# A change to a kernel

A Trainium2 kernel in raw Bass for eight cores. Each change is traced through the code before it is run; then its result is given, and at the end why.

## The inputs

The reference program's inputs, by name, type and shape, before any split over the cores:

~~~text
L0_attn_x: float32 [4, 4096, 1024]
L0_attn_w_down_q: float32 [512, 1024]
L0_attn_w_down_kv: float32 [512, 1024]
L0_attn_w_up_q: float32 [1024, 512]
L0_attn_w_up_k: float32 [1024, 512]
L0_attn_w_up_v: float32 [1024, 512]
L0_attn_w_out: float32 [1024, 1024]
L0_attn_ln_scale: float32 [1024]
L0_attn_ln_bias: float32 [1024]
L0_ffn_attention_mask: float32 [4, 1, 4096, 4096]
L0_ffn_position_ids: int32 [4, 4096]
L0_ffn_router_w: float32 [1024, 1]
L0_ffn_router_b: float32 [1]
L0_ffn_wq: float32 [1024, 1024]
L0_ffn_wk: float32 [1024, 1024]
L0_ffn_wv: float32 [1024, 1024]
L0_ffn_wo: float32 [1024, 1024]
L0_ffn_w1: float32 [1024, 4096]
L0_ffn_w2: float32 [4096, 1024]
L0_ffn_ln1: float32 [1024]
L0_ffn_ln2: float32 [1024]
~~~

## The kernel

This version passes the check below. Parts that the changes do not touch are left out, as marked.

~~~python
import numpy as np
import ml_dtypes
import concourse.bass as bass
import concourse.mybir as mybir
from concourse.bass_core_rust import IndirectOffsetOnAxis
F32 = mybir.dt.float32
BF16 = mybir.dt.bfloat16
I32 = mybir.dt.int32
AF = mybir.ActivationFunctionType
ALU = mybir.AluOpType
AXX = mybir.AxisListType.X
C0G = 0.7978845608028654
C1G = C0G * 0.044715
PI = 3.141592653589793
TWO_PI = 2.0 * PI
S, SQ, D, C, F = 4096, 2048, 1024, 512, 4096
NP = 8
NT = S // 128
NQT = SQ // 128
NBLK = S // 512
NQB = SQ // 512
DC, CC = D // 128, C // 128
KSEL, KC = 512, 511
NKC = S // 128
NU = NP * NQB
NS = NU * NKC
HEAD = NBLK - 2
RING = 8
QUADS = NKC // 4
PROJ_PACE = 5
BIG = float(2 * S)
SHUF = [i ^ 1 for i in range(32)]
def host_constants(perm):
# ... lines 34 to 46 left out
    return {
# ... lines 48 to 59 left out
        "c_iota": np.tile(np.arange(KSEL, dtype=np.float32), (128, 1)),
    }
CONST_SPECS = [
# ... lines 63 to 68 left out
    def __init__(self):
        self.n = {}
        self.k = 0
        self.last = None
    def up(self, sem):
        self.n[sem.name] = self.n.get(sem.name, 0) + 1
        self.k += 1
        self.last = (sem, self.n[sem.name])
        return sem, 1
class Side:
    def __init__(self, head, ffn, proj, outp):
        self.head = head
        self.ffn, self.proj, self.outp = ffn, proj, outp
        self.pair, self.due, self.done = 0, [], -1
        self.left = {p: proj(p) for p in range(1, NP)}
        self.open = set(range(1, NP))
        self.ffn_open, self.spare = True, 0
        self.now, self.turns = 0, 0
        self.steps = self.run()
    def may(self):
        return self.turns * PROJ_PACE <= self.now % (NQB * NKC)
    def fill(self):
        if self.spare:
            self.spare -= 1
            return
        yield from self.units()
        p, n = self.pair + 1, 0
        if p in self.open and self.may():
            self.turns += 1
            for end in self.left[p]:
                n += 1
                yield
                if end:
                    break
            else:
                self.open.discard(p)
        if n:
            self.spare = n - 1
        else:
            yield
    def units(self):
        while self.due:
            u = self.due.pop(0)
            if u == NU - NQB:
                for _ in self.ffn:
                    yield
                self.ffn_open = False
            if u >= NU - NQB:
                yield from self.outp(u - (NU - NQB))
            self.done = u
    def run(self):
        for _ in self.head:
            yield
        while True:
            yield from self.units()
            ran = False
            for end in self.ffn:
                ran = True
                if end is None:
                    yield from self.fill()
                    continue
                yield
                if end:
                    break
            else:
                self.ffn_open = False
            for _ in range(1):
                yield from self.units()
                p = self.pair + 1
                if p in self.open and self.may():
                    self.turns += 1
                    for end in self.left[p]:
                        ran = True
                        yield
                        if end:
                            break
                    else:
                        self.open.discard(p)
            if not ran:
                yield
    def step(self, i):
        self.now = i
        u, kc = divmod(i, NKC)
        if kc == (20 if u == NU - NQB + 1 else 12) and u > 0:
            self.due.append(u - 1)
        next(self.steps)
        if i % (NQB * NKC) == NQB * NKC - 1:
            while self.pair + 1 in self.open:
                next(self.steps)
            self.pair += 1
            self.turns = 0
    def finish(self):
        self.due.append(NU - 1)
        while self.done < NU - 1:
            next(self.steps)
GATHER_STEPS = 16
MASK_STEPS = 24
POS_STEPS = 4
FINAL_STEPS = 29
BASE_AT = (15, 26)
BASE_OUT = (22, 31)
QUOT_AT = (5, 6, 8, 9, 11, 12)
X1_STEPS = 14
RMS_STEPS = 12
BASES = 2 * NQT
THR = 32
ROUNDS = 7
ROUND_STEPS = 8
NCONST = 4
NLATE = 8
SEMS = (
    "a_bh a_bt a_c a_ex a_fex a_fl a_h a_ht a_own a_r a_r1 a_rm a_sin a_th a_un a_zt dA0 dA1 dA2 dA3 dBS dBX "
    "dC dL1 dL2 dMA0 dMA1 dMK dMT0 dMT1 dMT2 dO0 dO1 dOT0 dOT1 dPB dPC dPS dPW dRB dRW dSG0 dSG1 dST dSTW dTB dUA "
    "dUB dUK0 dUK1 dW10 dW11 dW12 dW13 dW20 dW21 dWD dWQ dCL dWO dWS0 dWS1 dX0 dX1 dX2 dX3 dX4 "
    "dX5 dXB dXS0 dXS1 dY0 dY1 dY2 dY3 dZS dZX0 dZX1 dZX2 dZX3 g_nb g_own g_vt p_al p_av p_c p_oh p_sc p_tp p_turn "
    "p_vb v_b v_b2 v_bs v_dig v_fo v_fr v_g v_gw v_hn v_idx v_mt v_mv v_nh v_oh v_ot v_own v_pr "
    "v_rm v_rope v_sc v_st v_tab v_tk v_turn v_u v_vb v_w v_wa v_y v_z ").split()
def build_program():
    nc = bass.Bass("TRN2", target_bir_lowering=False, dynamic_dma_scratch_size=8192)
    def ein(name, shape, dt=F32):
        return nc.dram_tensor(name, shape, dt, kind="ExternalInput").ap()
    def eout(name, shape, dt=F32):
        return nc.dram_tensor(name, shape, dt, kind="ExternalOutput").ap()
    x_in = ein("x", [S, D])
    m_in = ein("m", [4 * S, S // 4])
    pos_in = ein("pos", [128, NT], I32)
    wdq_t = ein("wdq_t", [D, C]); wdkv_t = ein("wdkv_t", [D, C])
    wuq_t = ein("wuq_t", [C, D]); wuk_t = ein("wuk_t", [C, D]); wuv_t = ein("wuv_t", [C, D])
    wo_t = ein("wo_t", [D, D])
    g2_in = ein("g2", [128, DC]); b2_in = ein("b2", [128, DC])
    rw_in = ein("rw", [D]); rb_in = ein("rb", [1])
    fwq = ein("fwq", [D, D]); fwk = ein("fwk", [D, D]); fwv = ein("fwv", [D, D]); fwo = ein("fwo", [D, D])
    fw1 = ein("fw1", [D, F]); fw2 = ein("fw2", [F, D])
    ln1_in = ein("ln1", [D]); ln2_in = ein("ln2", [D])
    cst = {nm: ein(nm, sh, dt) for nm, sh, dt in CONST_SPECS}
    y_out = eout("y", [SQ, D])
    o_scr = eout("o_scr", [NP, 128, SQ], BF16)
    sg_scr = eout("sg_scr", [SQ, D])
    a_scr = eout("a_scr", [SQ, D])
    st_scr = eout("st_scr", [S, 8])
    pos_scr = eout("pos_scr", [KSEL])
    mt_scr = eout("mt_scr", [S, KSEL])
    wuq_b = eout("wuq_b", [C, D], BF16); wuk_b = eout("wuk_b", [C, D], BF16); wuv_b = eout("wuv_b", [C, D], BF16)
    wo_b = eout("wo_b", [D, D], BF16)
    def sb(name, shape, dt):
        return nc.alloc_sbuf_tensor(name, shape, dt).ap()
    ckv = sb("ckv", [128, CC, S], BF16)
    cq = sb("cq", [128, CC, SQ], BF16)
    ctab = sb("ctab", [128, S], BF16)
    stab = sb("stab", [128, S], BF16)
    kt = sb("kt", [128, 2, S], BF16)
    vt = sb("vt", [128, 2, NKC, 192], BF16)
    qt = sb("qt", [128, 2, SQ], BF16)
    pt = sb("pt", [128, RING, 1024], BF16)
    r_q = sb("r_q", [128, 512], BF16)
    r_s = sb("r_s", [128, 512], BF16)
    osa = sb("osa", [128, 512], F32)
    osb = sb("osb", [128, 512], F32)
    den = sb("den", [128, 512], F32)
    dinv = sb("dinv", [128, 16], F32)
    dswp = sb("dswp", [128, 16], F32)
    bx = sb("bx", [128, 512], F32)
    bs = sb("bs", [128, 512], F32)
    rln, r12, nmr, w_pm = (den[:, NT * k:NT * k + NT] for k in range(4))
    bn = den[:, 128:152].rearrange("p (a c) -> p a c", a=2)
    tok, pos = osb[:, 0:NT].bitcast(I32), osb[:, NT:2 * NT].bitcast(I32)
    bxo = bx.bitcast(BF16)[:, 0:512]
    ots = sb("ots", [128, 512], BF16)
    wk = sb("wk", [128, 2, CC, 128], BF16)
    wq = sb("wq", [128, 2, CC, 128], BF16)
    wv = sb("wv", [128, 2, CC, 128], BF16)
    idbf = sb("idbf", [128, 128], BF16)
    upper = sb("upper", [128, 128], BF16)
    ones = sb("ones", [128, 128], BF16)
    kpad = sb("kpad", [128, 64], BF16)
    before = sb("before", [32, 32], BF16)
    small = sb("small", [128, 7], F32)
    g2c = sb("g2c", [128, DC], F32)
    b2c = sb("b2c", [128, DC], F32)
    b2bf = sb("b2bf", [128, DC], BF16)
    vb = sb("vb", [128, 2 * CC], F32)
    rbc = sb("rbc", [128, 1], F32)
    mv = sb("mv", [128, NT, 2], F32)
    w_all = sb("w_all", [128, NT], F32)
    r1 = sb("r1", [128, NT], F32)
    r13 = sb("r13", [128, NT], F32)
    r1h = sb("r1h", [128, NT], F32)
    nmh = sb("nmh", [128, NT], F32)
    tk = sb("tk", [128, 16], F32)
    tokhl = sb("tokhl", [128, 2 * NT + 1], BF16)
    self_ = sb("self_", [128, 8], F32)
    padc = sb("padc", [128, 1], F32)
    selc = sb("selc", [128, 8], I32)
    selh = sb("selh", [128, 16], I32)
    stc = sb("stc", [128, 4, 8], F32)
    rm = sb("rm", [128, 4, 3], F32)
    FKB = 66
    FA = sb("FA", [128, FKB * 512], BF16)
    def fb(kb, n):
        return FA[:, int(kb * 512):int(kb * 512) + n]
    def ff(kb, n):
        return FA[:, int(kb * 512):int(kb * 512) + 2 * n].bitcast(F32)
    def fi(kb, n):
        return FA[:, int(kb * 512):int(kb * 512) + 2 * n].bitcast(I32)
    xb = [ff(kb, D) for kb in (0, 4, 8, 12, 56, 60)]
    hb_ = [fb(16 + 2 * j, D) for j in range(2)]
    ht = [fb(20 + 8 * j, DC * 512).rearrange("p (c t) -> p c t", c=DC) for j in range(2)]
# ... lines 276 to 330 left out
    PS = nc.alloc_psum_tensor("PS", [128, 2048], F32).ap()
    PA = nc.alloc_psum_tensor("PA", [128, 512], F32).ap()
    PB = nc.alloc_psum_tensor("PB", [128, 512], F32).ap()
    PG = nc.alloc_psum_tensor("PG", [128, 1024], F32).ap()
# ... lines 335 to 337 left out
    def s_bank(i):
        return PS[:, (i % 2) * 1024:(i % 2) * 1024 + 1024]
    def o_buf(u):
        return bxo if u > NU - NQB and u % 2 else ots
    def unit(u):
        return u // NQB, u % NQB
    sem = {n: nc.alloc_semaphore(n) for n in SEMS}
    TURN, ROPE, AT = {}, {}, {}
    def c_turns(b):
        return 0 if b < 0 else 4 * (b + 1) + 4 * min(b + 1, NQB)
    def downs(b, j):
        if b == 0:
            return ([(0, 0), (0, 1), (0, 2), (0, 3)], [], [(1, 0), (1, 1)], [(1, 2), (1, 3)])[j]
        return [(0, j), (1, j)] if b < NQB else [(0, j)]
    def tensor_prog(e):
        t = Count()
        ropes = [0]
        def bank(key=None):
            k = t.k
            if k >= 2:
                e.wait_ge(sem["v_turn"], k - 1)
            if key is not None:
                TURN[key] = k + 1
            return gb[k % 2]
        def rope_key(key):
            ropes[0] += 1
            ROPE[key] = ropes[0]
        def k_turn(p, tb):
            b = bank()
            rope_key(("k", p, tb))
            for cc in range(CC):
                m = e.matmul(b, wk[:, p % 2, cc, :], ckv[:, cc, tb * 512:(tb + 1) * 512], start=(cc == 0), stop=(cc == CC - 1))
                if cc == 1:
                    yield False
            m.then_inc(*t.up(sem["p_turn"]))
            yield True
        def q_turn(p, tb):
            b = bank()
            rope_key(("q", p, tb))
            for cc in range(CC):
                m = e.matmul(b, wq[:, p % 2, cc, :], cq[:, cc, tb * 512:(tb + 1) * 512], start=(cc == 0), stop=(cc == CC - 1))
                if cc == 1:
                    yield False
            m.then_inc(*t.up(sem["p_turn"]))
            yield True
        def v_turn(p, n):
            b = bank(("v", p, n))
            for h in range(4):
                tile = 4 * n + h
                for cc in range(CC):
                    m = e.matmul(b[:, h * 128:(h + 1) * 128], ckv[:, cc, tile * 128:(tile + 1) * 128], wv[:, p % 2, cc, :],
                                 start=(cc == 0), stop=(cc == CC - 1))
                if h == 1:
                    yield False
            m.then_inc(*t.up(sem["p_turn"]))
            yield True
        def proj(p):
            if p == 1:
                e.wait_ge(sem["dUB"], 48)
            else:
                e.wait_ge(sem[f"dUK{p % 2}"], 48 * (p // 2))
            for tb in range(NBLK):
                yield from k_turn(p, tb)
            for tb in range(NQB):
                yield from q_turn(p, tb)
            for n in range(NBLK):
                yield from v_turn(p, n)
        def outp(qb):
            e.wait_ge(sem["dWO"], 16)
            e.wait_ge(sem[f"dOT{qb % 2}"], 16 * (qb // 2 + 1))
            e.wait_ge(sem["v_ot"], NU - NQB + qb + 1)
            for c in range(4):
                for hb in range(2):
# ... lines 411 to 418 left out
        def ffn():
# ... lines 420 to 523 left out
            for fp in range(NP):
# ... lines 525 to 540 left out
                for kc in range(4):
                    e.wait_ge(sem["a_fex"], 4 * fp + kc + 1)
                    for h in range(2):
                        m = e.matmul(b[64 * h:64 * h + 64, :], fv[:, kc, fp * 128 + 64 * h:fp * 128 + 64 * h + 64], fp_[:, kc, h * 512:(h + 1) * 512],
# ... lines 545 to 548 left out
                yield True
                b = bank(("den", fp))
                for kc in range(4):
                    for h in range(2):
# ... lines 553 to 617 left out
        def head():
            for b2 in range(HEAD, NBLK):
                yield from k_turn(0, b2)
                yield from v_turn(0, b2)
        def transposes(it):
            e.wait_ge(sem["a_h"], it + 1)
            if it >= 2:
                e.wait_ge(sem["a_ht"], it - 1)
            if it == 0:
                e.wait_ge(sem["dC"], 16 * NCONST)
            for dc in range(DC):
                m = e.transpose(tpb[it % 2][:, dc * 128:(dc + 1) * 128], hb_[it % 2][:, dc * 128:(dc + 1) * 128], idbf)
            m.then_inc(sem["p_tp"], 1)
        def bias_products(row):
            e.wait_ge(sem["a_un"], row + 1)
            e.wait_ge(sem["v_b2"], 1)
            for cs in range(CC):
                for dc in range(DC):
                    m = e.matmul(gb[1][:, 4 * row + cs:4 * row + cs + 1], (ukv, uq)[row][:, dc, cs * 128:(cs + 1) * 128], b2bf[:, dc:dc + 1],
                                 start=(dc == 0), stop=(dc == DC - 1))
            m.then_inc(sem["p_vb"], 1)
        nc_ = 0
        for it in range(NT + 4):
# ... lines 641 to 646 left out
            if 0 <= b1 < NBLK:
                e.wait_ge(sem["a_ht"], 4 * (b1 + 1))
                for row, o in downs(b1, j):
                    if nc_ in (0, 4):
                        e.wait_ge(sem["v_gw"], 1 + nc_ // 4)
                    if nc_ >= 4:
                        e.wait_ge(sem["a_c"], nc_ - 3)
                    for dc in range(DC):
                        m = e.matmul(cb[nc_ % 4], (wdkv, wdq)[row][:, dc, o * 128:(o + 1) * 128], ht[b1 % 2][:, dc, :], start=(dc == 0), stop=(dc == DC - 1))
# ... lines 656 to 662 left out
            if 0 <= b2 < HEAD:
                e.wait_ge(sem["a_c"], c_turns(b2))
                if b2 + j == 0:
                    e.wait_ge(sem["dUA"], 48)
# ... lines 667 to 676 left out
        side = Side(head(), ffn(), proj, outp)
        e.wait_ge(sem["a_ht"], NT)
        e.wait_ge(sem["a_c"], c_turns(NBLK - 1))
        e.wait_ge(sem["g_vt"], 1)
        e.wait_ge(sem["dCL"], 16 * NLATE)
# ... lines 682 to 702 left out
    def tensor_scores(e, i):
# ... lines 704 to 709 left out
        if i >= 2:
            e.wait_ge(sem["a_ex"], i - 1)
        sb_ = s_bank(i)
        for h in range(2):
# ... lines 714 to 716 left out
    def tensor_av(e, q, cross):
# ... lines 718 to 721 left out
        else:
            e.wait_ge(sem["a_ex"], 4 * q + 4)
            if q:
                e.wait_ge(sem["p_av"], q)
            if kc == 0 and u > 0:
                e.wait_ge(sem["a_fl"], u)
            if qb == 0:
                e.wait_ge(sem["v_turn"], TURN[("v", p, kc // 4)])
# ... lines 730 to 736 left out
    def vector_prog(e):
# ... lines 738 to 742 left out
        def turn():
            e.wait_ge(sem["p_turn"], t.k + 1)
            return gb[t.k % 2]
        def own():
            e.wait_ge(*c.last)
        def rope(cos, sin, dst):
            b = turn()
            if not ropes[0]:
                e.wait_ge(sem["dTB"], 32)
            if ropes[0]:
                e.wait_ge(sem["v_rope"], ropes[0])
            if frope[0]:
                e.wait_ge(sem["v_fr"], frope[0])
            e.tensor_copy(r_q, b).then_inc(*t.up(sem["v_turn"]))
            e.wait_ge(sem["v_turn"], t.k)
            e.stream_shuffle(r_s.bitcast(I32), r_q.bitcast(I32), SHUF).then_inc(*c.up(sem["v_own"]))
            e.tensor_tensor(dst, r_q, cos, ALU.mult).then_inc(*c.up(sem["v_own"]))
            own()
            e.tensor_tensor(r_s, r_s, sin, ALU.mult).then_inc(*c.up(sem["v_own"]))
            own()
            e.tensor_tensor(dst, dst, r_s, ALU.add).then_inc(sem["v_rope"], 1)
            ropes[0] += 1
        def ffn_rope(dst, fp):
            b = turn()
            e.wait_ge(sem["v_rope"], ropes[0])
            if frope[0]:
                e.wait_ge(sem["v_fr"], frope[0])
            if fp >= 2:
                e.wait_ge(sem["v_fo"], fp - 1)
            e.tensor_copy(r_q, b).then_inc(*t.up(sem["v_turn"]))
            e.wait_ge(sem["v_turn"], t.k)
            e.stream_shuffle(r_s.bitcast(I32), r_q.bitcast(I32), SHUF).then_inc(*c.up(sem["v_own"]))
            e.tensor_tensor(fot, r_q, fcos, ALU.mult).then_inc(*c.up(sem["v_own"]))
            own()
            e.tensor_tensor(rtmp, r_s, fsin, ALU.mult).then_inc(*c.up(sem["v_own"]))
            own()
            e.tensor_tensor(dst, fot, rtmp, ALU.add).then_inc(sem["v_fr"], 1)
            frope[0] += 1
        def k_turn(p, tb):
            yield False
            rope(ctab[:, tb * 512:(tb + 1) * 512], stab[:, tb * 512:(tb + 1) * 512], kt[:, p % 2, tb * 512:(tb + 1) * 512])
            yield True
        def q_turn(p, tb):
            yield False
            rope(ctab[:, tb * 512:(tb + 1) * 512], stab[:, tb * 512:(tb + 1) * 512], qt[:, p % 2, tb * 512:(tb + 1) * 512])
            yield True
        def v_turn(p, n):
            yield False
            b = turn().rearrange("p (t a d) -> p t a d", t=4, a=2)
            if n == 0 and p >= 2:
                e.wait_ge(sem["p_av"], QUADS * NQB * (p - 1))
            to = vt[:, p % 2, 4 * n:4 * n + 4, :].rearrange("p t (a d) -> p t a d", a=3)
            e.tensor_copy(to[:, :, 0:3:2, :], b).then_inc(*t.up(sem["v_turn"]))
            yield True
        def proj(p):
            for tb in range(NBLK):
                yield from k_turn(p, tb)
            for tb in range(NQB):
                yield from q_turn(p, tb)
            for n in range(NBLK):
                yield from v_turn(p, n)
        def head():
            for b2 in range(HEAD, NBLK):
                yield from k_turn(0, b2)
                yield from v_turn(0, b2)
        def quotient(u, k):
            if k == 0:
                e.wait_ge(sem["a_fl"], u + 1)
                e.wait_ge(sem["v_b"], min(BASES, 2 * u + 2))
                e.transpose(den[64:128, :], osa[64:128, :]).then_inc(*c.up(sem["v_own"]))
            elif k == 1:
                e.transpose(den[0:64, :], osb[0:64, :]).then_inc(*c.up(sem["v_own"]))
            elif k == 2:
                own()
                e.reciprocal(dinv[64:128, :], den[64:128, 0:512:32]).then_inc(*c.up(sem["v_own"]))
                e.reciprocal(dinv[0:64, :], den[0:64, 0:512:32]).then_inc(*c.up(sem["v_own"]))
                own()
                e.tensor_copy(dswp[0:64, :], dinv[64:128, :]).then_inc(*c.up(sem["v_own"]))
                e.tensor_copy(dswp[64:128, :], dinv[0:64, :]).then_inc(*c.up(sem["v_own"]))
            elif k == 3:
                own()
                e.transpose(den.rearrange("p (b j) -> p b j", j=32), dswp.unsqueeze(2).broadcast_to([128, 16, 32])).then_inc(*c.up(sem["v_own"]))
            elif k == 4:
                if 1 <= u <= NU - NQB:
                    e.wait_ge(sem[f"dO{(u - 1) % 2}"], 16 * ((u - 1) // 2 + 1))
                if u == NU - NQB + 1:
                    e.wait_ge(sem["dBS"], 32 * BASES)
                if u >= NU - NQB + 2:
                    e.wait_ge(sem["p_turn"], TURN[("op", u - (NU - NQB) - 2, 3, 1)])
                own()
                e.tensor_tensor(o_buf(u)[0:64, :], osa[0:64, :], den[0:64, :], ALU.mult).then_inc(*c.up(sem["v_own"]))
            elif k == 5:
                e.tensor_tensor(o_buf(u)[64:128, :], osb[64:128, :], den[64:128, :], ALU.mult).then_inc(sem["v_ot"], 1)
        def base(j, k):
            if k == 0:
                e.wait_ge(sem["a_bh"], j + 1)
                e.wait_ge(sem["a_bt"], j + 1)
                e.scalar_tensor_tensor(bs, bs, 1.0, den, ALU.add, ALU.mult).then_inc(sem["v_bs"], 1)
            elif k == 1:
                e.wait_ge(sem["v_bs"], 2 * j + 1)
                e.tensor_tensor(den, den, bs, ALU.mult).then_inc(sem["v_bs"], 1)
            elif k == 2:
                e.wait_ge(sem["v_bs"], 2 * j + 2)
                e.scalar_tensor_tensor(bx, den, 2.0, bx, ALU.mult, ALU.add).then_inc(sem["v_b"], 1)
        def outp(qb):
            for cc in range(4):
                n = qb * 4 + cc
                sg, a = sgt[n % 2], at[n % 4]
                for hb in range(2):
                    yield
                    yield
                    h = slice(hb * 512, hb * 512 + 512)
                    b = turn()
                    if hb == 0:
                        e.wait_ge(sem[f"dSG{n % 2}"], 16 * (n // 2 + 1))
                        e.wait_ge(sem[f"dA{n % 4}"], 16 * (n // 4 + 1))
                    e.tensor_tensor(sg[:, h], b, sg[:, h], ALU.mult).then_inc(*t.up(sem["v_turn"]))
                    e.wait_ge(sem["v_turn"], t.k)
                    e.tensor_tensor(a[:, h], sg[:, h], a[:, h], ALU.add).then_inc(sem["v_y"], 1)
                    yield
        def ffn():
            lo, hi, st, thr, cnt, tmp, pas, nd = (tk[:, k:k + 1] for k in range(8))
            e.wait_ge(sem["v_wa"], 1)
            e.wait_ge(sem["p_c"], c_turns(NBLK - 1))
            e.wait_ge(sem["dCL"], 16 * NLATE)
            e.tensor_copy(tokf, tok).then_inc(*c.up(sem["v_own"]))
            e.tensor_reduce(tmp, w_all, AXX, ALU.max, apply_absolute_value=True).then_inc(*c.up(sem["v_own"]))
            own()
            e.tensor_scalar(diag, idbf, tmp, None, ALU.mult).then_inc(sem["v_tk"], 1)
            yield None
            b = turn()
            e.tensor_reduce(tmp, b[:, 0:128], AXX, ALU.max).then_inc(*t.up(sem["v_turn"]))
            e.wait_ge(sem["v_turn"], t.k)
            e.tensor_scalar(hi, tmp, 1.01, 1e-30, ALU.mult, ALU.add).then_inc(*c.up(sem["v_own"]))
            own()
            e.tensor_scalar(lo, hi, -1.0, None, ALU.mult).then_inc(*c.up(sem["v_own"]))
            yield True
            for r in range(ROUNDS):
                own()
                e.tensor_tensor(st, hi, lo, ALU.subtract).then_inc(*c.up(sem["v_own"]))
                own()
                e.tensor_scalar(st, st, 1.0 / (THR + 1), None, ALU.mult).then_inc(*c.up(sem["v_own"]))
                own()
                e.tensor_scalar(thrs, iota[:, 1:THR + 1], st, lo, ALU.mult, ALU.add).then_inc(*c.up(sem["v_own"]))
                own()
                e.tensor_tensor(pas32, w_all.unsqueeze(1).broadcast_to([128, THR, NT]),
                                thrs.unsqueeze(2).broadcast_to([128, THR, NT]), ALU.is_ge).then_inc(*c.up(sem["v_own"]))
                yield None
                yield None
                own()
                e.tensor_reduce(flags, pas32, AXX, ALU.add).then_inc(*c.up(sem["v_own"]))
                own()
                e.tensor_copy(cntb, flags).then_inc(sem["v_tk"], 1)
                for _ in range(ROUND_STEPS - 2):
                    yield None
                b = turn()
                e.tensor_scalar(flags, b[:, 0:THR], float(KSEL), 0.0, ALU.is_ge, ALU.add, accum_out=pas).then_inc(*t.up(sem["v_turn"]))
                e.wait_ge(sem["v_turn"], t.k)
                e.tensor_scalar(tmp, pas, 1.0, None, ALU.add).then_inc(*c.up(sem["v_own"]))
                e.tensor_scalar(thr, pas, THR - 0.5, 1.0e30, ALU.is_ge, ALU.mult).then_inc(*c.up(sem["v_own"]))
                own()
                e.tensor_scalar(tmp, tmp, st, lo, ALU.mult, ALU.add).then_inc(*c.up(sem["v_own"]))
                own()
                e.tensor_tensor(tmp, tmp, thr, ALU.max).then_inc(*c.up(sem["v_own"]))
                own()
                e.tensor_tensor(hi, hi, tmp, ALU.min).then_inc(*c.up(sem["v_own"]))
                e.tensor_scalar(lo, pas, st, lo, ALU.mult, ALU.add).then_inc(*c.up(sem["v_own"]))
                yield True
            own()
            e.tensor_scalar(mhi, w_all, hi, None, ALU.is_ge).then_inc(*c.up(sem["v_own"]))
            e.tensor_scalar(mtmp, w_all, lo, None, ALU.is_ge).then_inc(*c.up(sem["v_own"]))
            own()
            e.tensor_tensor(mtie, mtmp, mhi, ALU.subtract).then_inc(sem["v_tk"], 1)
            for _ in range(3):
                yield None
            b = turn()
            e.tensor_copy(crep, b[0:32, 0:128]).then_inc(*c.up(sem["v_own"]))
            e.tensor_reduce(tmp, b[:, 256:288], AXX, ALU.add).then_inc(*t.up(sem["v_turn"]))
            e.wait_ge(sem["v_turn"], t.k)
            own()
            e.tensor_scalar(nd, tmp, -1.0, float(KC), ALU.mult, ALU.add).then_inc(sem["v_tk"], 1)
            yield True
            for _ in range(2):
                yield None
            b = turn()
            e.wait_ge(sem["v_tk"], ROUNDS + 3)
            e.tensor_scalar(mtmp, b[:, 0:32], nd, None, ALU.is_le).then_inc(*t.up(sem["v_turn"]))
            e.wait_ge(sem["v_turn"], t.k)
            e.tensor_tensor(mtmp, mtmp, mtie, ALU.mult).then_inc(*c.up(sem["v_own"]))
            own()
            e.tensor_tensor(msel, mtmp, mhi, ALU.add).then_inc(sem["v_tk"], 1)
# ... lines 934 to 948 left out
            e.tensor_tensor(rank, rank, msel, ALU.mult).then_inc(*c.up(sem["v_own"]))
            own()
            e.scalar_tensor_tensor(ridx, rank, float(KSEL), tokf, ALU.add, ALU.add).then_inc(*c.up(sem["v_own"]))
            yield True
            own()
            def onehot(it):
                if it >= 4:
                    e.wait_ge(sem["p_oh"], it - 3)
                e.tensor_scalar(oh[it % 4], iota, ridx[:, it:it + 1], None, ALU.is_equal).then_inc(sem["v_oh"], 1)
# ... lines 958 to 968 left out
                              b[0:2, :].rearrange("d (g k i) -> d g k i", g=4, k=4)[:, :, k, :]).then_inc(*c.up(sem["v_own"]))
# ... lines 970 to 980 left out
            e.tensor_scalar(self_[:, 3:8:4], self_[:, 3:8:4], padc, None, ALU.add).then_inc(*c.up(sem["v_own"]))
# ... lines 982 to 993 left out
                e.scalar_tensor_tensor(x, x, stc[:, k, 1:2], ln1b, ALU.subtract, ALU.mult).then_inc(*c.up(sem["v_own"]))
# ... lines 995 to 1008 left out
            e.tensor_scalar(th, th, invb, None, ALU.mult).then_inc(*c.up(sem["v_own"]))
            for j, shift in ((0, 0.0), (1, PI / 2.0)):
                if j:
                    e.wait_ge(sem["a_sin"], 1)
                own()
                e.tensor_scalar(tw, th, 1.0 / TWO_PI, 0.5 + shift / TWO_PI, ALU.mult, ALU.add).then_inc(*c.up(sem["v_own"]))
                own()
                e.tensor_copy(tz, tw).then_inc(*c.up(sem["v_own"]))
                own()
                e.tensor_copy(tw, tz).then_inc(*c.up(sem["v_own"]))
                own()
                e.scalar_tensor_tensor(tw, tw, -TWO_PI, th, ALU.mult, ALU.add).then_inc(*c.up(sem["v_own"]))
                own()
                e.tensor_scalar(tw, tw, shift, None, ALU.add).then_inc(*c.up(sem["v_own"]))
                yield None
                own()
                e.tensor_scalar(tzf, tw, PI, TWO_PI, ALU.is_gt, ALU.mult).then_inc(*c.up(sem["v_own"]))
                own()
                e.tensor_tensor(tw, tw, tzf, ALU.subtract).then_inc(*c.up(sem["v_own"]))
                own()
                e.tensor_scalar(tzf, tw, -PI, TWO_PI, ALU.is_lt, ALU.mult).then_inc(*c.up(sem["v_own"]))
# ... lines 1030 to 1035 left out
            for n in range(16):
# ... lines 1037 to 1041 left out
                if n == 3:
                    e.wait_ge(sem["a_sin"], 2)
                    e.tensor_scalar(fsin, fsin, sgnb, None, ALU.mult).then_inc(sem["v_tab"], 1)
                mask_rows()
# ... lines 1046 to 1050 left out
            def qk(fp):
                for j in range(2):
                    yield False
                    yield False
                    if fp + j == 0:
                        e.wait_ge(sem["v_tab"], 1)
                        e.wait_ge(sem["dMT0"], 64 * 3)
                        e.wait_ge(sem["dMT1"], 64 * 3)
                        e.wait_ge(sem["dMT2"], 64 * 2)
                    ffn_rope((fq if j == 0 else fk)[fp % 2], fp)
                    AT["f"] = side.now
                    yield True
            yield from qk(0)
            for fp in range(NP):
                for kc in range(4):
                    n = 4 * fp + kc
                    for h in range(2):
# ... lines 1068 to 1070 left out
                        if n >= 2:
                            e.wait_ge(sem["a_fex"], n - 1)
                        if kc + h == 0 and fp:
                            e.wait_ge(sem["v_fo"], fp)
# ... lines 1075 to 1090 left out
                b = turn()
                e.wait_ge(sem["a_fex"], 4 * fp + 4)
                e.reciprocal(ms[1][:, 0:512], b).then_inc(*t.up(sem["v_turn"]))
                e.wait_ge(sem["v_turn"], t.k)
# ... lines 1095 to 1101 left out
                    e.tensor_scalar(x1[:, kk, :], x1[:, kk, :], stc[:, kk, 1:2], stc[:, kk, 2:3], ALU.subtract, ALU.mult).then_inc(*c.up(sem["v_own"]))
# ... lines 1103 to 1115 left out
                e.scalar_tensor_tensor(hn, x1[:, k, :], 1.0, x1[:, k, :], ALU.mult, ALU.mult, accum_out=rm[:, k, 0:1]).then_inc(*c.up(sem["v_own"]))
# ... lines 1117 to 1121 left out
            for k in range(4):
                if k == 0:
                    e.wait_ge(sem["a_rm"], 1)
                    e.wait_ge(sem["dL2"], 16)
                if k:
# ... lines 1127 to 1135 left out
            def gelu_end(k):
                e.wait_ge(sem["a_th"], k + 1)
                e.scalar_tensor_tensor(h1g[:, k % 8, :], gu[k % 2], 1.0, gh[k % 2], ALU.add, ALU.mult).then_inc(sem["v_g"], 1)
            for g in range(4):
# ... lines 1140 to 1152 left out
                    e.tensor_tensor(gu[k % 2], gh[k % 2], gh[k % 2], ALU.mult).then_inc(*c.up(sem["v_own"]))
# ... lines 1154 to 1176 left out
                    e.tensor_scalar(x1[:, k, :], x1[:, k, :], stc[:, k, 0:1], None, ALU.mult).then_inc(*c.up(sem["v_own"]))
# ... lines 1178 to 1183 left out
                e.tensor_scalar(zt, zx[k], stc[:, k, 1:2], stc[:, k, 2:3], ALU.subtract, ALU.mult).then_inc(*c.up(sem["v_own"]))
# ... lines 1185 to 1191 left out
            for k in range(4):
                e.wait_ge(sem["a_zt"], k + 1)
                e.scalar_tensor_tensor(zs[k], zs[k], 1.0, x1[:, k, :], ALU.add, ALU.mult).then_inc(*c.up(sem["v_own"]))
                own()
                e.tensor_scalar(zt, zx[k], stc[:, k, 1:2], stc[:, k, 2:3], ALU.subtract, ALU.mult).then_inc(*c.up(sem["v_own"]))
                yield None
                e.tensor_scalar(zs[k], zs[k], 0.5, None, ALU.mult).then_inc(*c.up(sem["v_own"]))
                own()
                e.tensor_tensor(zt, zt, zs[k], ALU.mult).then_inc(*c.up(sem["v_own"]))
# ... lines 1201 to 1221 left out
        for it in range(NT + 4):
# ... lines 1223 to 1236 left out
                e.bn_stats(bn[:, it % 2, 0:6], x[:, 0:512]).then_inc(*c.up(sem["v_own"]))
                e.bn_stats(bn[:, it % 2, 6:12], x[:, 512:1024]).then_inc(*c.up(sem["v_own"]))
# ... lines 1239 to 1246 left out
            if it == NT:
                e.wait_ge(sem["a_r1"], 2)
                e.wait_ge(sem["dRB"], 16)
                e.wait_ge(sem["v_w"], NT)
                e.tensor_tensor(w_all, w_pm, r1, ALU.mult).then_inc(*c.up(sem["v_own"]))
                e.tensor_scalar(r1h, r1, 0.5, None, ALU.mult).then_inc(*c.up(sem["v_own"]))
                own()
                e.tensor_scalar(w_all, w_all, rbc, None, ALU.add).then_inc(sem["v_wa"], 1)
                e.scalar_tensor_tensor(nmh, mv[:, :, 0], -1.0, r1h, ALU.mult, ALU.mult).then_inc(sem["v_nh"], 1)
                e.wait_ge(sem["v_wa"], 1)
                e.wait_ge(sem["a_h"], NT)
                e.wait_ge(sem["dCL"], 16 * NLATE)
                e.tensor_copy(statt[:, :, 5], pos).then_inc(*c.up(sem["v_own"]))
                e.memset(statt[:, :, 6:8], 0.0).then_inc(*c.up(sem["v_own"]))
                e.tensor_copy(statt[:, :, 0], w_all).then_inc(*c.up(sem["v_own"]))
                e.tensor_copy(statt[:, :, 1], mv[:, :, 0]).then_inc(*c.up(sem["v_own"]))
                e.tensor_copy(statt[:, :, 2], r1).then_inc(*c.up(sem["v_own"]))
                e.tensor_copy(statt[:, :, 3], r13).then_inc(*c.up(sem["v_own"]))
# ... lines 1265 to 1291 left out
    def scalar_prog(e):
        c = Count()
        def proj(p):
            for _ in range(2 * NBLK + NQB):
                yield False
                yield True
        def head():
            for _ in range(2 * (NBLK - HEAD)):
                yield False
                yield True
        def outp(qb):
            for _ in range(24):
                yield
        def copies(u):
            e.wait_ge(sem["p_av"], QUADS * (u + 1))
            if u >= 1:
                e.wait_ge(sem["v_ot"], u)
            e.activation(osa, PA, AF.Copy).then_inc(*c.up(sem["a_own"]))
            e.activation(osb, PB, AF.Copy).then_inc(sem["a_fl"], 1)
        def rest(n):
            for _ in range(n - 1):
                yield False
            yield True
        def ffn():
# ... lines 1316 to 1333 left out
            for j, to in ((0, fsin), (1, fcos)):
                yield None
                e.wait_ge(sem["v_sc"], j + 1)
                e.activation(to, tw, AF.Sin).then_inc(sem["a_sin"], 1)
                yield None
                yield None
# ... lines 1340 to 1345 left out
            for fp in range(NP):
                for kc in range(4):
# ... lines 1348 to 1351 left out
                    if fp:
                        e.wait_ge(sem["p_turn"], TURN[("den", fp - 1)])
                    e.activation(fp_[:, kc, :], ms[n % 2], AF.Exp).then_inc(sem["a_fex"], 1)
                    yield None
                if fp + 1 < NP:
# ... lines 1357 to 1367 left out
            for n in range(RMS_STEPS):
                if n == 6:
                    e.wait_ge(sem["v_rm"], 1)
                    e.activation(rm[:, :, 2], rm[:, :, 1], AF.Ln).then_inc(*c.up(sem["a_own"]))
                    e.wait_ge(*c.last)
                    e.activation(rm[:, :, 2], rm[:, :, 2], AF.Exp, scale=-0.5).then_inc(sem["a_rm"], 1)
                yield None
            for _ in range(4):
# ... lines 1376 to 1379 left out
            for g in range(4):
                for f in range(8):
                    k = 8 * g + f
                    yield False
                    yield False
                    e.wait_ge(sem["v_u"], k + 1)
                    e.activation(gu[k % 2], gu[k % 2], AF.Tanh, scale=C1G).then_inc(sem["a_th"], 1)
                    yield True
                for _ in range(2):
                    yield None
                for _ in range(8):
                    yield from rest(3)
            for _ in range(6):
                yield None
            for k in range(4):
                yield None
                e.wait_ge(sem["v_pr"], k + 1)
                e.activation(zs[k], x1[:, k, :], AF.Tanh, scale=0.5).then_inc(sem["a_zt"], 1)
                yield None
            for _ in range(15):
                yield None
        e.dma_start(out=rwb, in_=rw_in.partition_broadcast(128)).then_inc(sem["dRW"], 16)
        for dst, src in ((small, cst["c_small"]), (idbf, cst["c_idbf"]), (g2c, g2_in), (b2c, b2_in)):
            e.dma_start(out=dst, in_=src).then_inc(sem["dC"], 16)
        e.dma_start(out=rbc, in_=rb_in.partition_broadcast(128)).then_inc(sem["dRB"], 16)
        e.wait_ge(sem["dC"], 16 * NCONST)
        def rstd(it):
            e.wait_ge(sem["v_mv"], it + 1)
            e.activation(rln[:, it:it + 1], mv[:, it, 1:2], AF.Ln, bias=e10, scale=1.0 + 1e-5).then_inc(*c.up(sem["a_own"]))
            e.wait_ge(*c.last)
            e.activation(r12[:, it:it + 1], rln[:, it:it + 1], AF.Exp, scale=-0.5).then_inc(sem["a_r"], 1)
        def normed(k):
            e.wait_ge(sem["g_nb"], k + 1)
            if k >= 2:
                e.wait_ge(sem["p_tp"], k - 1)
            e.activation(hb_[k % 2], xb[k % 6], AF.Identity, bias=nmr[:, k:k + 1], scale=r12[:, k:k + 1]).then_inc(sem["a_h"], 1)
        def turned(k):
            tb, jj = divmod(k, 4)
            e.wait_ge(sem["p_tp"], k + 1)
            if jj == 0 and tb >= 2:
                e.wait_ge(sem["p_c"], c_turns(tb - 2))
            e.activation(ht[tb % 2][:, :, jj * 128:(jj + 1) * 128], tpb[k % 2].rearrange("p (c t) -> p c t", c=DC), AF.Copy).then_inc(sem["a_ht"], 1)
        down_at = {6 + 4 * b + j: downs(b, j) for b in range(NBLK) for j in range(4)}
        down_at[6], down_at[7] = downs(0, 0)[0:2], downs(0, 0)[2:4]
        nc_ = 0
        for it in range(NT + 6):
            if it <= 3:
                rstd(it)
            if 1 <= it <= NT:
                normed(it - 1)
            if 1 <= it <= 4:
                turned(it - 1)
            if 4 <= it < NT:
                rstd(it)
            if 6 <= it <= NT + 1:
                turned(it - 2)
            b1 = (it - 6) // 4
            if it == 7:
                for dst, src in ((ctab, cst["c_ctab"]), (stab, cst["c_stab"])):
                    e.dma_start(out=dst, in_=src).then_inc(sem["dTB"], 16)
            for row, o in down_at.get(it, ()):
                if nc_ in (0, 4):
                    e.wait_ge(sem["v_vb"], 1 + nc_ // 4)
                e.wait_ge(sem["p_c"], nc_ + 1)
                e.activation((ckv, cq)[row][:, o, b1 * 512:(b1 + 1) * 512], cb[nc_ % 4], AF.Identity,
                             bias=vb[:, CC * row + o:CC * row + o + 1]).then_inc(sem["a_c"], 1)
                nc_ += 1
            if it in (4, 7):
                e.wait_ge(sem["dWD" if it == 4 else "dWQ"], 16)
                st, w = ((skv, ukv), (sq, uq))[it // 5]
                e.activation(w, st, AF.Copy).then_inc(sem["a_un"], 1)
            if it == NT:
                e.wait_ge(sem["v_mv"], NT)
                e.wait_ge(sem["a_r"], NT)
                e.activation(rln, mv[:, :, 1], AF.Ln, bias=e5).then_inc(*c.up(sem["a_own"]))
                e.wait_ge(*c.last)
                e.activation(r1, rln, AF.Exp, scale=-0.5).then_inc(sem["a_r1"], 1)
                e.wait_ge(sem["a_r1"], 1)
                e.activation(rln, mv[:, :, 1], AF.Ln, bias=e11, scale=1.0 + 1e-6).then_inc(*c.up(sem["a_own"]))
                e.wait_ge(*c.last)
                e.activation(r13, rln, AF.Exp, scale=-0.5).then_inc(sem["a_r1"], 1)
        side = Side(head(), ffn(), proj, outp)
        e.wait_ge(sem["v_w"], NT)
        for i in range(NS):
            u, kc = divmod(i, NKC)
            p, qb = unit(u)
            e.wait_ge(sem["p_sc"], i + 1)
            if i >= RING:
                e.wait_ge(sem["p_av"], (i - RING) // 4 + 1)
            e.activation(pt[:, i % RING, :], s_bank(i), AF.Exp, scale=0.125).then_inc(sem["a_ex"], 1)
            if u and kc == 3:
                copies(u - 1)
            if kc in BASE_AT and 2 * u < BASES:
                j = 2 * u + BASE_AT.index(kc)
                n = j // 2
                e.wait_ge(sem["v_nh"], 1)
                e.wait_ge(sem["dBX"], 16 * (j + 1))
                if u:
                    e.wait_ge(sem["v_ot"], u)
                if j:
                    e.wait_ge(sem["v_b"], j)
                e.activation(den, bx, AF.Identity, bias=nmh[:, n:n + 1], scale=r1h[:, n:n + 1]).then_inc(sem["a_bh"], 1)
                e.activation(bs, bx, AF.Tanh, bias=nmh[:, n:n + 1], scale=r1h[:, n:n + 1]).then_inc(sem["a_bt"], 1)
            if kc == 20 and 0 < u <= NU - NQB:
                e.wait_ge(sem["v_ot"], u)
                pp, qq = unit(u - 1)
                e.dma_start(out=o_scr[pp, :, qq * 512:(qq + 1) * 512], in_=ots).then_inc(sem[f"dO{(u - 1) % 2}"], 16)
            if kc == 16 and qb == 1 and p + 2 < NP:
                e.wait_ge(sem["v_rope"], ROPE[("q", p, NQB - 1)])
                e.wait_ge(sem["dPC"], 16 * 3)
                e.wait_ge(sem["p_turn"], TURN[("v", p, NBLK - 1)])
                for dst, src in ((wk, wuk_b), (wq, wuq_b), (wv, wuv_b)):
                    e.dma_start(out=dst[:, p % 2], in_=src[:, (p + 2) * 128:(p + 3) * 128].rearrange("(cc p) o -> p cc o", p=128)).then_inc(sem[f"dUK{p % 2}"], 16)
            if i >= 3:
                side.step(i - 3)
        copies(NU - 1)
        for i in range(NS - 3, NS):
            side.step(i)
        side.finish()
    def sync_prog(e):
        for it in range(NT):
            if it >= 6:
                e.wait_ge(sem["v_w"], it - 5)
                e.wait_ge(sem["a_h"], it - 5)
            e.dma_start(out=xb[it % 6], in_=x_in[it * 128:(it + 1) * 128, :]).then_inc(sem[f"dX{it % 6}"], 16)
            if it in (3, 5):
                st, w = ((skv, wdkv_t), (sq, wdq_t))[it // 4]
                e.dma_start(out=st, in_=w.rearrange("(c p) o -> p c o", p=128)).then_inc(sem["dWQ" if it == 5 else "dWD"], 16)
            if it == 12:
                for dst, src in ((upper, cst["c_upper"]), (ones, cst["c_ones"]), (kpad, cst["c_kpad"]), (before, cst["c_before"]),
                                 (tok, cst["c_tok"]), (pos, pos_in), (tokhl, cst["c_tokhl"]), (iota, cst["c_iota"])):
                    e.dma_start(out=dst, in_=src).then_inc(sem["dCL"], 16)
        sync_base_in(e, 0)
        e.wait_ge(sem["p_c"], c_turns(NBLK - 1))
        e.dma_start(out=ln1b, in_=ln1_in.partition_broadcast(128)).then_inc(sem["dL1"], 16)
        for i in range(NS):
            u, kc = divmod(i, NKC)
            for j, k0 in ((2 * u, BASE_OUT[0]), (2 * u + 1, BASE_OUT[1])):
                if kc == k0 and 0 <= j < BASES:
                    sync_base_out(e, j)
                    if j + 1 < BASES:
                        e.wait_ge(sem["dBS"], 32 * (j + 1))
                        sync_base_in(e, j + 1)
            if i == AT["st"]:
                e.wait_ge(sem["v_st"], 1)
                e.dma_start(out=st_scr.rearrange("(t p) c -> p t c", p=128), in_=statt).then_inc(sem["dSTW"], 16)
            for part in range(8):
                if i == AT[("mt", part)]:
                    e.wait_ge(sem["v_mt"], 2 * (4 * (part // 2) + 3) + part % 2 + 1)
                    for g in range(4):
                        e.dma_start(out=mt_scr[part * 512:(part + 1) * 512, 128 * g:128 * g + 128].rearrange("(b i) q -> i b q", i=32),
                                    in_=m2[part % 3][32 * g:32 * g + 32].rearrange("i b k j -> i b (k j)")).then_inc(sem[f"dMT{part % 3}"], 16)
            if i == AT["hn"]:
                e.wait_ge(sem["dST"], 16 * 4)
                e.dma_start(out=pos_scr.rearrange("(k p) -> p k", p=128), in_=stc[:, :, 5], allow_slow_non_contiguous=True).then_inc(sem["dPS"], 16)
            if i == AT["hn"] + 8:
                e.wait_ge(sem["dPS"], 16)
                e.wait_ge(sem["dSTW"], 16)
                e.dma_start(out=th, in_=pos_scr.partition_broadcast(128)).then_inc(sem["dPB"], 16)
            if i == AT["f"]:
                e.wait_ge(sem["v_fr"], 2 * NP)
                e.dma_start(out=ln2b, in_=ln2_in.partition_broadcast(128)).then_inc(sem["dL2"], 16)
        e.wait_ge(sem["dZS"], 16 * 8)
        e.wait_ge(sem["dO0"], 16 * (NU - NQB) // 2)
        e.wait_ge(sem["dO1"], 16 * (NU - NQB) // 2)
        e.wait_ge(sem["dPW"], 16)
        e.dma_start(out=wo, in_=wo_b.rearrange("(c p) o -> p c o", p=128)).then_inc(sem["dWO"], 16)
        for qb in range(2):
            e.dma_start(out=ot[qb], in_=o_scr[0:7, :, qb * 512:(qb + 1) * 512].rearrange("c p t -> p c t")).then_inc(sem[f"dOT{qb}"], 16)
        for n in range(NQT):
            if n >= 2:
                e.wait_ge(sem["v_y"], 2 * (n - 1))
            e.dma_start(out=sgt[n % 2], in_=sg_scr[n * 128:(n + 1) * 128, :]).then_inc(sem[f"dSG{n % 2}"], 16)
            if n >= 4:
                e.wait_ge(sem[f"dY{n % 4}"], 16 * (n // 4))
            e.dma_start(out=at[n % 4], in_=a_scr[n * 128:(n + 1) * 128, :]).then_inc(sem[f"dA{n % 4}"], 16)
            if n >= 2:
                e.dma_start(out=y_out[(n - 2) * 128:(n - 1) * 128, :], in_=at[(n - 2) % 4]).then_inc(sem[f"dY{(n - 2) % 4}"], 16)
            if n in (6, 10):
                qb = (n + 2) // 4
                e.wait_ge(sem["p_turn"], TURN[("op", qb - 2, 3, 1)])
                e.dma_start(out=ot[qb % 2], in_=o_scr[0:7, :, qb * 512:(qb + 1) * 512].rearrange("c p t -> p c t")).then_inc(sem[f"dOT{qb % 2}"], 16)
        for n in (NQT - 2, NQT - 1):
            e.wait_ge(sem["v_y"], 2 * (n + 1))
            e.dma_start(out=y_out[n * 128:(n + 1) * 128, :], in_=at[n % 4]).then_inc(sem[f"dY{n % 4}"], 16)
        for k in range(4):
            e.wait_ge(sem[f"dY{k}"], 16 * 4)
    def sync_base_in(e, j):
        n, h = divmod(j, 2)
        e.dma_start(out=bx, in_=x_in[n * 128:(n + 1) * 128, h * 512:(h + 1) * 512]).then_inc(sem["dBX"], 16)
    def sync_base_out(e, j):
        n, h = divmod(j, 2)
        e.wait_ge(sem["v_b"], j + 1)
        e.dma_start(out=sg_scr[n * 128:(n + 1) * 128, h * 512:(h + 1) * 512], in_=bs).then_inc(sem["dBS"], 16)
        e.dma_start(out=a_scr[n * 128:(n + 1) * 128, h * 512:(h + 1) * 512], in_=bx).then_inc(sem["dBS"], 16)
    def gpsimd_prog(e):
        c = Count()
        def own():
            e.wait_ge(*c.last)
        def gather(out, src, k, done, top=S):
            e.indirect_dma_start(out, None, src, IndirectOffsetOnAxis(selc[:, k:k + 1], 0), bounds_check=top - 1, oob_is_err=False).then_inc(sem[done], 16)
        e.memset(vt[:, :, :, 64:128], 1.0).then_inc(sem["g_vt"], 1)
        for it in range(NT):
            e.wait_ge(sem["a_r"], it + 1)
            e.tensor_scalar(nmr[:, it:it + 1], mv[:, it, 0:1], r12[:, it:it + 1], -1.0, ALU.mult, ALU.mult).then_inc(sem["g_nb"], 1)
            if it not in (6, 16):
# ... lines 1586 to 1639 left out
        for k in range(4):
            gather(x1[:, k, :], x_in, k, "dXB")
        e.wait_ge(sem["p_turn"], TURN[("den", NP - 1)])
        for k in range(4):
            load_w1(e, k)
# ... lines 1645 to 1659 left out
        for k in range(4):
            gather(zx[k], x_in, k, f"dZX{k}")
        e.wait_ge(sem["dBS"], 32 * BASES)
        for k in range(4):
            e.wait_ge(sem["v_z"], k + 1)
# ... lines 1665 to 1667 left out
    def load_w(e, dst, src, qn):
        e.dma_start(out=dst.rearrange("p (c o) -> p c o", c=DC), in_=src[:, qn * 256:(qn + 1) * 256].rearrange("(c p) o -> p c o", p=128)).then_inc(sem[f"dWS{qn % 2}"], 16)
    def load_qk(e, fp):
        for j, src in ((0, fwq), (1, fwk)):
            e.dma_start(out=wsl[fp % 2][:, j * 1024:(j + 1) * 1024].rearrange("p (c o) -> p c o", c=DC),
                        in_=src[:, fp * 128:(fp + 1) * 128].rearrange("(c p) o -> p c o", p=128)).then_inc(sem[f"dWS{fp % 2}"], 16)
    def load_w1(e, k):
        e.dma_start(out=w1s[k % 4], in_=fw1[:, k * 128:(k + 1) * 128].rearrange("(c p) f -> p c f", p=128)).then_inc(sem[f"dW1{k % 4}"], 16)
    def load_w2(e, g, hb):
        e.dma_start(out=w2s[hb], in_=fw2[g * 1024:(g + 1) * 1024, hb * 512:(hb + 1) * 512].rearrange("(c p) o -> p c o", p=128)).then_inc(sem[f"dW2{hb}"], 16)
    def gather_mask(e, c, n):
        h, k = divmod(n, 4)
        if n >= 2:
            e.wait_ge(sem["v_mt"], 2 * (n - 1))
        if k == 3:
            e.memset(m1[n % 2], 0.0).then_inc(*c.up(sem["g_own"]))
            e.wait_ge(*c.last)
        e.indirect_dma_start(m1[n % 2], None, m_in, IndirectOffsetOnAxis(selh[:, n:n + 1], 0),
                             bounds_check=4 * S - 1, oob_is_err=False).then_inc(sem[f"dMA{n % 2}"], 16)
# ... lines 1687 to 1701 left out
    for core in range(2 * x.shape[0]):
# ... lines 1703 to 1727 left out
def kernel(**inputs):
    from concourse.bass_utils import run_bass_kernel_spmd
    nc = build_program()
    in_maps = make_in_maps(inputs)
    res = run_bass_kernel_spmd(nc, in_maps, core_ids=list(range(len(in_maps))))
    out = np.zeros((inputs["L0_attn_x"].shape[0], S, D), np.float32)
    for core, r in enumerate(res.results):
        b, half = core // 2, core % 2
        out[b, half * SQ:(half + 1) * SQ] = r["y"]
    return out
~~~

## The check

Each version is built for the chip and then run in the instruction-level simulator with its race detector on. The run must end, and the outputs must be finite and agree with the reference within bounds. A version can fail by a data race, a semaphore race, a deadlock, NaN or inf, wrong values, a read of memory that it has not written, or a refusal by the build. The simulator fills memory that was never written with NaN and refuses most reads of bytes that still belong to an earlier tile.

## Change 1, to the kernel above

~~~diff
--- before.py
+++ after.py
@@ -177,7 +177,7 @@
 NCONST = 4
 NLATE = 8
 SEMS = (
-    "a_bh a_bt a_c a_ex a_fex a_fl a_h a_ht a_own a_r a_r1 a_rm a_sin a_th a_un a_zt dA0 dA1 dA2 dA3 dBS dBX "
+    "a_bt a_c a_ex a_fex a_fl a_h a_ht a_own a_r a_r1 a_rm a_sin a_th a_un a_zt dA0 dA1 dA2 dA3 dBS dBX "
     "dC dL1 dL2 dMA0 dMA1 dMK dMT0 dMT1 dMT2 dO0 dO1 dOT0 dOT1 dPB dPC dPS dPW dRB dRW dSG0 dSG1 dST dSTW dTB dUA "
     "dUB dUK0 dUK1 dW10 dW11 dW12 dW13 dW20 dW21 dWD dWQ dCL dWO dWS0 dWS1 dX0 dX1 dX2 dX3 dX4 "
     "dX5 dXB dXS0 dXS1 dY0 dY1 dY2 dY3 dZS dZX0 dZX1 dZX2 dZX3 g_nb g_own g_vt p_al p_av p_c p_oh p_sc p_tp p_turn "
@@ -835,7 +835,10 @@
                 e.tensor_tensor(o_buf(u)[64:128, :], osb[64:128, :], den[64:128, :], ALU.mult).then_inc(sem["v_ot"], 1)
         def base(j, k):
             if k == 0:
-                e.wait_ge(sem["a_bh"], j + 1)
+                n = j // 2
+                e.wait_ge(sem["dBX"], 16 * (j + 1))
+                e.tensor_scalar(den, bx, r1h[:, n:n + 1], nmh[:, n:n + 1], ALU.mult, ALU.add).then_inc(*c.up(sem["v_own"]))
+                own()
                 e.wait_ge(sem["a_bt"], j + 1)
                 e.scalar_tensor_tensor(bs, bs, 1.0, den, ALU.add, ALU.mult).then_inc(sem["v_bs"], 1)
             elif k == 1:
@@ -1474,11 +1477,9 @@
                 n = j // 2
                 e.wait_ge(sem["v_nh"], 1)
                 e.wait_ge(sem["dBX"], 16 * (j + 1))
-                if u:
-                    e.wait_ge(sem["v_ot"], u)
                 if j:
                     e.wait_ge(sem["v_b"], j)
-                e.activation(den, bx, AF.Identity, bias=nmh[:, n:n + 1], scale=r1h[:, n:n + 1]).then_inc(sem["a_bh"], 1)
+                    e.wait_ge(sem["dBS"], 32 * j)
                 e.activation(bs, bx, AF.Tanh, bias=nmh[:, n:n + 1], scale=r1h[:, n:n + 1]).then_inc(sem["a_bt"], 1)
             if kc == 20 and 0 < u <= NU - NQB:
                 e.wait_ge(sem["v_ot"], u)
~~~

### Trace

1. The diff, in order.
 - `SEMS` loses `a_bh`.
 - `base(j, 0)` on the vector engine drops the `a_bh` wait. It gains a `dBX` wait at 16(j+1), a `tensor_scalar` from `bx` with pointers `r1h`, `nmh` into `den`, a `v_own` increment and `own()`.
 - The scalar loop drops the `v_ot` wait and the Identity activation into `den`, and gains `dBS >= 32*j` before Tanh writes `bs`.

2. Removed name. The printed setter and the printed waiter of `a_bh` are both removed, and no other printed line names it.

3. Arithmetic and legality. The Identity computed `scale*bx + bias` with `r1h` and `nmh`. The new line multiplies by `r1h[:, n]` and adds `nmh[:, n]`, with n = j // 2 on both sides. All operands are SBUF fp32 and both pointers are [128,1] of one dtype, as the Trainium skill's VectorE page requires. j = 0 and 1 use column 0, j = 17 uses column 8, j = 31 uses column 15; `r1h` has 32. The values agree.

4. Does `bx` hold chunk j? `sync_base_in` increments `dBX` by 16 per chunk. Chunk j+1 is requested only after `dBS >= 32*(j+1)`, so one load is in flight and 16(j+1) means chunk j has landed in full: 16 at j = 0, 288 at j = 17, 512 at j = 31. `base(j, 2)` overwrites `bx` only after the `v_bs` waits, which follow `own()` and `a_bt`. Both readers have finished by then.

5. `bs`. The new wait asks for 32j: nothing at j = 0, 32 at j = 1, 992 at j = 31. The stores of chunk j need `v_b >= j+1`, hence Tanh j, so they cannot fill that count early. The `dBX` wait already implies those stores ended, so no cycle appears.

6. Who else uses the bytes of `den` at j = 0? `rln, r12, nmr, w_pm` are its columns 0 to 127, and `bn` is 128 to 151. The former writer was the scalar engine, which itself read `r12` and `nmr`; now the vector engine writes. Could it overtake `normed`? At `it == NT` the vector queue runs `e.wait_ge(sem["a_h"], NT)`, so all 32 `normed` reads are done. `e.wait_ge(sem["a_r1"], 2)` covers the `rln` reads through the `r13` Exp. GpSimd's `nmr` writes and `r12` reads come before `g_nb`, which `normed` awaited. `w_pm` is read by the `w_all` product, followed by `own()`. The alias is closed.

7. Are `r1h` and `nmh` visible on the vector queue itself? The scalar engine waited for `v_nh`; `base` does not. `r1h` is followed by `own()`. `nmh` has only `v_nh`, but later vector instructions come before unit 0, kc 15. In the first side steps `head` runs ropes, each with `e.wait_ge(sem["v_turn"], t.k)` for an instruction issued after `nmh`. The passing kernel already uses such an inference: `copies` writes `osa` under `a_own`, yet `quotient` reads it after only `a_fl`, set by the next scalar instruction. The Trainium skill calls the ScalarE and VectorE queues strict FIFO.

8. Does losing `v_ot` expose `den`? `quotient(u-1, 5)` reads `den[64:128]` for unit u, with `QUOT_AT` ending at 12; the base starts at `BASE_AT` 15 on the scalar side. Reader and new writer now share the vector queue, and side steps with `own()` or `v_turn` waits lie between in the usual case. The vector loop that places `base` is left out, so the exact step is unseen. A read followed by a write in one FIFO queue gives no printed reordering. For j = 2u+1, the `dBX` wait implies `v_b >= 2u+1`, so `base(2u, 2)` has finished reading `den`. In the other direction, `quotient(u, 0)` waits `v_b >= min(32, 2u+2)`, past both bases.

9. Does `v_ot` guard anything else on the scalar queue? Tanh reads `bx`, `nmh` and `r1h` and writes `bs`. `bxo` overlaps `bx`, but `o_buf` uses it only for odd u > 28, while bases end in unit 15. `copies` and the `o_scr` store keep their own `v_ot` waits.

10. Neighbours. After `tensor_scalar`, `own()` waits for exactly that increment before `scalar_tensor_tensor` reads `den`. That instruction then writes `bs`, after `a_bt`. Vector waits for a sync load that depends on earlier bases and on the waits ahead of it in the sync queue; at j = 0 it has no wait of its own.

11. Weighing. The riskiest access is the vector write of `den` over the head phase's columns; `a_h >= NT` and `a_r1 >= 2` close it. The residual doubt is the same-queue reuse after `quotient(u-1, 5)`, should the detector ask for an explicit wait there. The forecast is a pass.

Verdict before the run: it passes the check (chance of passing: 80 in 100).

### Result

The version failed with a data race.

~~~text
RaceCondition: Single-core race (core 0)
WRITE(den) without proper synchronization with prior op READ(den) which is DVE instruction #412, but this WRITE is only synchronized with DVE instructions through #409.
Prior Instruction I-13347 : DVE TensorTensor out=[dt.bfloat16@ots_set+32768:[[512, 64], [1, 512]]] in=[dt.float32@osb_set+32768:[[512, 64], [1, 512]], dt.float32@den_set+32768:[[512, 64], [1, 512]]] op=AluOpType.mult  update:S[v_ot]++1
Current Instruction I-13351 : DVE TensorScalarPtr out=[dt.float32@den_set:[[512, 128], [1, 512]]] in=[dt.float32@bx_set:[[512, 128], [1, 512]], dt.float32@r1h_set+2:[[32, 128], [1, 1]], dt.float32@nmh_set+2:[[32, 128], [1, 1]]] op0=AluOpType.mult reverse0=False op1=AluOpType.add reverse1=False apply_transpose=False is_tensor_scalar_addr=False is_scalar_tensor_tensor=False is_tensor_tensor_scan=False negate_second_output=False  update:S[v_own]++1
~~~

## Trying a fix

The message concerns two DVE instructions. The prior one, #412, is the product in `quotient(u, 5)` that reads `den[64:128]` and increments `v_ot`; the current one is the new `tensor_scalar` in `base(j, 0)`, ordered only through #409. Its pointers `r1h+2` and `nmh+2` give n = 2, so j is 4 or 5 and the reader likely belongs to unit 1. Step 8 took the FIFO queue for enough, but no wait covers that read's completion. `dBX` does not cover it either: it follows from earlier bases. The change dropped the scalar wait `v_ot >= u` while moving the write of `den`. The repair can supply that count before the new write. Unit n's bases need quotients 0 to n-1, hence `v_ot >= n`; restoring it before Tanh would order `bs`, not `den`.

~~~diff
--- before.py
+++ after.py
@@ -837,4 +837,6 @@
             if k == 0:
                 n = j // 2
+                if n:
+                    e.wait_ge(sem["v_ot"], n)
                 e.wait_ge(sem["dBX"], 16 * (j + 1))
                 e.tensor_scalar(den, bx, r1h[:, n:n + 1], nmh[:, n:n + 1], ALU.mult, ALU.add).then_inc(*c.up(sem["v_own"]))
~~~

For n = 2 the wait asks for 2, the increments of `quotient(0, 5)` and `quotient(1, 5)`, so the read of `den` has finished before the write. Both are issued earlier on the same queue, as the message shows for its pair, so a deadlock is unlikely. At n = 0 nothing is asked. The left-out placement of `base` and a second race hidden behind this one remain as small risks; `nmh` passed for the earlier chunks. Chance of passing: 90 in 100.

The patched version passed the check.

The run confirms that waiting for `v_ot` at n before the `tensor_scalar` gives the order that was missing, and that no second fault lay behind it in this check; the patched version was not run on a chip. The patch cures the fault and keeps the move: Tanh still runs without the `v_ot` wait. It gives up only the freedom of the vector queue to start this write while its own quotient is unfinished.

## Why change 1 failed

The deciding rule comes from the message: between two vector instructions, being issued later on the same queue does not order a write after an earlier read; a wait on that read's increment, or on that of a later compute instruction of that engine, does. Before the change, the scalar loop's `e.wait_ge(sem["v_ot"], u)` gave this order. The Trainium skill's VectorE page measures stale data for a same-engine read after a write; this pair is a write after a read, and neither version was run on a chip, so the message alone does not show harm there.

The trace in hindsight. Step 8 went to the exact pair, then closed it with "A read followed by a write in one FIFO queue gives no printed reordering". Queue order was taken for completion order, and `own()` or `v_turn` waits "in the usual case" were assumed between them without a line for every unit.

The printed code points the other way. `rope` runs `e.wait_ge(sem["v_rope"], ropes[0])` before it overwrites `r_q` and `r_s`, which this same engine read, and `quotient(u, 0)` waits on `v_b` before it overwrites `den`. The product at k = 5 increments `v_ot` alone, and `base` had no wait on it ahead of the new write.

Step 7 leaned on FIFO order and on the passing kernel too; that inference rests on a later instruction having been awaited, which was missing in step 8. Step 11 ranked the head-phase alias as riskiest and left the real fault as residual doubt.

To carry over. When a write moves to the engine that last read the buffer and a semaphore wait goes with the old writer, look on every trip for an explicit drain of that engine between the two, or for a wait on the increment of that read or of a later compute instruction of that engine, made directly or passed on through another engine's semaphore. Queue order between two vector instructions does not satisfy this detector.
